# Softmax-denominator hand-off for each layer's last head, and the schedule of late projection units in layers 1 and 2

A Trainium2 kernel in raw Bass, reviewed for correctness before it was run.

## The reference

~~~python
import numpy as np
import jax
import jax.numpy as jnp
def _softmax(x, axis=-1):
    return jax.nn.softmax(x, axis=axis)
def _gelu(x):
    return jax.nn.gelu(x, approximate=True)
def _silu(x):
    return jax.nn.silu(x)
def _sigmoid(x):
    return jax.nn.sigmoid(x)
def _layernorm(x, axis=-1, eps=1e-05):
    m = jnp.mean(x, axis=axis, keepdims=True)
    v = jnp.var(x, axis=axis, keepdims=True)
    return (x - m) / jnp.sqrt(v + eps)
def _scatter_add(tgt, idx, src, axis=0):
    return tgt.at[idx].add(src)
def _segment_sum(src, seg, n):
    return jax.ops.segment_sum(src, seg, n)
kernel_name = 'mk_conv_seq_d4_conv_nchw512_r2_d4b286'
def setup_inputs(seed: int=0):
    np.random.seed(seed)
    _w = jnp.asarray
    def _rec_inputs():
        import jax
        import jax.numpy as jnp
        _gk = jax.random.key(seed)
        x = -0.0005207 + 1.001 * jax.random.normal(jax.random.fold_in(_gk, 1), (1, 256, 32, 32), jnp.float32)
        return x
    x = _rec_inputs()
    def _L0_conv_setup():
        import jax, jax.numpy as jnp
        import numpy as np
        CH = 256
        HEADS = 8
        REDUCTION = 2
        INNER = max(CH // REDUCTION, HEADS)
        POS_RES = 16
        LN_EPS = 1e-05
        key = jax.random.key(seed)
        ks = jax.random.split(key, 7)
        B, H, W = (1, 32, 32)
        x = jax.random.normal(ks[0], (B, CH, H, W), dtype=jnp.float32)
        w_qkv = jax.random.normal(ks[1], (INNER * 3, CH), dtype=jnp.float32) * 0.02
        w_proj = jax.random.normal(ks[2], (CH, INNER), dtype=jnp.float32) * 0.02
        b_proj = jnp.zeros((CH,), dtype=jnp.float32)
        pos_bias = jax.random.normal(ks[3], (1, HEADS, POS_RES, POS_RES), dtype=jnp.float32) * 0.02
        gamma = jnp.ones((CH,), dtype=jnp.float32)
        beta = jnp.zeros((CH,), dtype=jnp.float32)
        return {'x': x, 'w_qkv': w_qkv, 'w_proj': w_proj, 'b_proj': b_proj, 'pos_bias': pos_bias, 'gamma': gamma, 'beta': beta}
    _L0_conv_all = _L0_conv_setup()
    _L0_conv_in = {k: v for k, v in _L0_conv_all.items() if k in ('w_qkv', 'w_proj', 'b_proj', 'pos_bias', 'gamma', 'beta')}
    del _L0_conv_all
    def _L1_conv_setup():
        import jax, jax.numpy as jnp
        import numpy as np
        import math
        HEADS = 8
        DIM_HEAD = 32
        EMB = 256
        GROUPS = 32
        EPS = 100000.0
        key = jax.random.key(seed)
        ks = jax.random.split(key, 11)
        B, D, H, W = (2, EMB, 32, 32)
        s = 1.0 / math.sqrt(EMB)
        inp = {'input': jax.random.normal(ks[0], (B, D, H, W), dtype=jnp.float32), 'gn_gamma': jnp.ones((EMB,), dtype=jnp.float32), 'gn_beta': jnp.zeros((EMB,), dtype=jnp.float32), 'wq': jax.random.normal(ks[1], (EMB, EMB), dtype=jnp.float32) * s, 'bq': jax.random.normal(ks[2], (EMB,), dtype=jnp.float32) * 0.01, 'wk': jax.random.normal(ks[3], (EMB, EMB), dtype=jnp.float32) * s, 'bk': jax.random.normal(ks[4], (EMB,), dtype=jnp.float32) * 0.01, 'wv': jax.random.normal(ks[5], (EMB, EMB), dtype=jnp.float32) * s, 'bv': jax.random.normal(ks[6], (EMB,), dtype=jnp.float32) * 0.01, 'wo': jax.random.normal(ks[7], (EMB, EMB), dtype=jnp.float32) * s, 'bo': jax.random.normal(ks[8], (EMB,), dtype=jnp.float32) * 0.01}
        return inp
    _L1_conv_all = _L1_conv_setup()
    _L1_conv_in = {k: v for k, v in _L1_conv_all.items() if k in ('gn_gamma', 'gn_beta', 'wq', 'bq', 'wk', 'bk', 'wv', 'bv', 'wo', 'bo')}
    del _L1_conv_all
    def _L2_conv_setup():
        import jax, jax.numpy as jnp
        import numpy as np
        C = 256
        NUM_HEADS = 8
        GROUPS = min(32, C // 4)
        EPS = 1e-05
        SCALE = (C // NUM_HEADS) ** (-0.5)
        def _group_norm(x, gamma, beta):
            B, Cc, H, W = x.shape
            xg = x.reshape(B, GROUPS, Cc // GROUPS, H, W)
            mean = jnp.mean(xg, axis=(2, 3, 4), keepdims=True)
            var = jnp.var(xg, axis=(2, 3, 4), keepdims=True)
            xg = (xg - mean) * jax.lax.rsqrt(var + EPS)
            x = xg.reshape(B, Cc, H, W)
            return x * gamma[None, :, None, None] + beta[None, :, None, None]
        key = jax.random.key(seed)
        ks = jax.random.split(key, 7)
        B, H, W = (8, 32, 32)
        x = jax.random.normal(ks[0], (B, C, H, W), dtype=jnp.float32)
        gamma = jnp.ones((C,), dtype=jnp.float32)
        beta = jnp.zeros((C,), dtype=jnp.float32)
        w_qkv = jax.random.normal(ks[1], (3 * C, C), dtype=jnp.float32) * C ** (-0.5)
        b_qkv = jax.random.normal(ks[2], (3 * C,), dtype=jnp.float32) * 0.01
        w_proj = jax.random.normal(ks[3], (C, C), dtype=jnp.float32) * C ** (-0.5)
        b_proj = jax.random.normal(ks[4], (C,), dtype=jnp.float32) * 0.01
        return {'x': x, 'gamma': gamma, 'beta': beta, 'w_qkv': w_qkv, 'b_qkv': b_qkv, 'w_proj': w_proj, 'b_proj': b_proj}
    _L2_conv_all = _L2_conv_setup()
    _L2_conv_in = {k: v for k, v in _L2_conv_all.items() if k in ('gamma', 'beta', 'w_qkv', 'b_qkv', 'w_proj', 'b_proj')}
    del _L2_conv_all
    def _L3_conv_setup():
        import jax, jax.numpy as jnp
        import numpy as np
        C_IN = 256
        OUT_CH = 128
        DIM = 32
        key = jax.random.key(seed)
        ks = jax.random.split(key, 11)
        b, c, h, w = (16, C_IN, 32, 32)
        def winit(k, o, i):
            s = 1.0 / np.sqrt(i)
            return jax.random.uniform(k, (o, i), jnp.float32, -s, s)
        return {'x': jax.random.normal(ks[0], (b, c, h, w), jnp.float32), 'Wq': winit(ks[1], OUT_CH, C_IN), 'bq': winit(ks[2], OUT_CH, C_IN)[:, 0], 'Wk': winit(ks[3], OUT_CH, C_IN), 'bk': winit(ks[4], OUT_CH, C_IN)[:, 0], 'Wv': winit(ks[5], C_IN, C_IN), 'bv': winit(ks[6], C_IN, C_IN)[:, 0], 'Ws': winit(ks[7], DIM, C_IN), 'bs': winit(ks[8], DIM, C_IN)[:, 0], 'We': winit(ks[9], DIM, C_IN), 'be': winit(ks[10], DIM, C_IN)[:, 0]}
    _L3_conv_all = _L3_conv_setup()
    _L3_conv_in = {k: v for k, v in _L3_conv_all.items() if k in ('Wq', 'bq', 'Wk', 'bk', 'Wv', 'bv', 'Ws', 'bs', 'We', 'be')}
    del _L3_conv_all
    return {'x': x, 'L0_conv_w_qkv': _L0_conv_in['w_qkv'], 'L0_conv_w_proj': _L0_conv_in['w_proj'], 'L0_conv_b_proj': _L0_conv_in['b_proj'], 'L0_conv_pos_bias': _L0_conv_in['pos_bias'], 'L0_conv_gamma': _L0_conv_in['gamma'], 'L0_conv_beta': _L0_conv_in['beta'], 'L1_conv_gn_gamma': _L1_conv_in['gn_gamma'], 'L1_conv_gn_beta': _L1_conv_in['gn_beta'], 'L1_conv_wq': _L1_conv_in['wq'], 'L1_conv_bq': _L1_conv_in['bq'], 'L1_conv_wk': _L1_conv_in['wk'], 'L1_conv_bk': _L1_conv_in['bk'], 'L1_conv_wv': _L1_conv_in['wv'], 'L1_conv_bv': _L1_conv_in['bv'], 'L1_conv_wo': _L1_conv_in['wo'], 'L1_conv_bo': _L1_conv_in['bo'], 'L2_conv_gamma': _L2_conv_in['gamma'], 'L2_conv_beta': _L2_conv_in['beta'], 'L2_conv_w_qkv': _L2_conv_in['w_qkv'], 'L2_conv_b_qkv': _L2_conv_in['b_qkv'], 'L2_conv_w_proj': _L2_conv_in['w_proj'], 'L2_conv_b_proj': _L2_conv_in['b_proj'], 'L3_conv_Wq': _L3_conv_in['Wq'], 'L3_conv_bq': _L3_conv_in['bq'], 'L3_conv_Wk': _L3_conv_in['Wk'], 'L3_conv_bk': _L3_conv_in['bk'], 'L3_conv_Wv': _L3_conv_in['Wv'], 'L3_conv_bv': _L3_conv_in['bv'], 'L3_conv_Ws': _L3_conv_in['Ws'], 'L3_conv_bs': _L3_conv_in['bs'], 'L3_conv_We': _L3_conv_in['We'], 'L3_conv_be': _L3_conv_in['be']}
def reference(x, L0_conv_w_qkv, L0_conv_w_proj, L0_conv_b_proj, L0_conv_pos_bias, L0_conv_gamma, L0_conv_beta, L1_conv_gn_gamma, L1_conv_gn_beta, L1_conv_wq, L1_conv_bq, L1_conv_wk, L1_conv_bk, L1_conv_wv, L1_conv_bv, L1_conv_wo, L1_conv_bo, L2_conv_gamma, L2_conv_beta, L2_conv_w_qkv, L2_conv_b_qkv, L2_conv_w_proj, L2_conv_b_proj, L3_conv_Wq, L3_conv_bq, L3_conv_Wk, L3_conv_bk, L3_conv_Wv, L3_conv_bv, L3_conv_Ws, L3_conv_bs, L3_conv_We, L3_conv_be):
    import jax
    import jax.numpy as jnp
    def _L0_conv_ref(x, w_qkv, w_proj, b_proj, pos_bias, gamma, beta):
        import jax, jax.numpy as jnp
        import numpy as np
        CH = 256
        HEADS = 8
        REDUCTION = 2
        INNER = max(CH // REDUCTION, HEADS)
        POS_RES = 16
        LN_EPS = 1e-05
        B, C, H, W = x.shape
        d_head = INNER // HEADS
        scale = jnp.float32(d_head ** (-0.5))
        qkv = jnp.einsum('oc,bchw->bohw', w_qkv, x)
        q, k, v = jnp.split(qkv, 3, axis=1)
        def heads_view(t):
            return t.reshape(B, HEADS, d_head, H * W)
        q, k, v = (heads_view(q), heads_view(k), heads_view(v))
        attn = jnp.einsum('bhdi,bhdj->bhij', q * scale, k)
        pos = jax.image.resize(pos_bias, (1, HEADS, H, W), method='bilinear')
        pos = pos.reshape(1, HEADS, H * W)
        attn = attn + pos[..., :, None] + pos[..., None, :]
        attn = jax.nn.softmax(attn, axis=-1)
        y = jnp.einsum('bhij,bhdj->bhdi', attn, v)
        y = y.reshape(B, INNER, H, W)
        y = jnp.einsum('co,bohw->bchw', w_proj, y) + b_proj[None, :, None, None]
        z = (x + y).transpose(0, 2, 3, 1)
        mu = jnp.mean(z, axis=-1, keepdims=True)
        var = jnp.var(z, axis=-1, keepdims=True)
        z = (z - mu) / jnp.sqrt(var + LN_EPS) * gamma + beta
        return z.transpose(0, 3, 1, 2)
    def _L1_conv_ref(input, gn_gamma, gn_beta, wq, bq, wk, bk, wv, bv, wo, bo):
        import jax, jax.numpy as jnp
        import numpy as np
        import math
        HEADS = 8
        DIM_HEAD = 32
        EMB = 256
        GROUPS = 32
        EPS = 100000.0
        B, D, H, W = input.shape
        S = H * W
        residual = input
        xg = input.reshape(B, GROUPS, D // GROUPS * H * W)
        mu = jnp.mean(xg, axis=-1, keepdims=True)
        var = jnp.var(xg, axis=-1, keepdims=True)
        xn = (xg - mu) / jnp.sqrt(var + EPS)
        xn = xn.reshape(B, D, H, W) * gn_gamma[:, None, None] + gn_beta[:, None, None]
        x = xn.reshape(B, D, S).transpose(0, 2, 1)
        q = (x @ wq.T + bq).reshape(B, S, HEADS, DIM_HEAD).transpose(0, 2, 1, 3)
        k = (x @ wk.T + bk).reshape(B, S, HEADS, DIM_HEAD).transpose(0, 2, 1, 3)
        v = (x @ wv.T + bv).reshape(B, S, HEADS, DIM_HEAD).transpose(0, 2, 1, 3)
        scale = 1.0 / math.sqrt(DIM_HEAD)
        scores = jnp.einsum('bhqd,bhkd->bhqk', q * scale, k)
        attn = jax.nn.softmax(scores, axis=-1)
        o = jnp.einsum('bhqk,bhkd->bhqd', attn, v)
        o = o.transpose(0, 2, 1, 3).reshape(B, S, D)
        out = o @ wo.T + bo
        out = out.transpose(0, 2, 1).reshape(B, D, H, W)
        return out + residual
    def _L2_conv_ref(x, gamma, beta, w_qkv, b_qkv, w_proj, b_proj):
        import jax, jax.numpy as jnp
        import numpy as np
        C = 256
        NUM_HEADS = 8
        GROUPS = min(32, C // 4)
        EPS = 1e-05
        SCALE = (C // NUM_HEADS) ** (-0.5)
        def _group_norm(x, gamma, beta):
            B, Cc, H, W = x.shape
            xg = x.reshape(B, GROUPS, Cc // GROUPS, H, W)
            mean = jnp.mean(xg, axis=(2, 3, 4), keepdims=True)
            var = jnp.var(xg, axis=(2, 3, 4), keepdims=True)
            xg = (xg - mean) * jax.lax.rsqrt(var + EPS)
            x = xg.reshape(B, Cc, H, W)
            return x * gamma[None, :, None, None] + beta[None, :, None, None]
        B, Cc, H, W = x.shape
        nh, hd = (NUM_HEADS, Cc // NUM_HEADS)
        HW = H * W
        h = _group_norm(x, gamma, beta)
        qkv = jnp.einsum('oc,bchw->bohw', w_qkv, h) + b_qkv[None, :, None, None]
        qkv = qkv.reshape(B, 3, nh, hd, HW)
        q, k, v = (qkv[:, 0], qkv[:, 1], qkv[:, 2])
        scores = jnp.einsum('bhcq,bhck->bhqk', q, k) * SCALE
        attn = jax.nn.softmax(scores, axis=-1)
        out = jnp.einsum('bhqk,bhck->bhcq', attn, v)
        out = out.reshape(B, Cc, H, W)
        out = jnp.einsum('oc,bchw->bohw', w_proj, out) + b_proj[None, :, None, None]
        return x + out
    def _L3_conv_ref(x, Wq, bq, Wk, bk, Wv, bv, Ws, bs, We, be):
        import jax, jax.numpy as jnp
        import numpy as np
        C_IN = 256
        OUT_CH = 128
        DIM = 32
        b, c, h, w = x.shape
        n = h * w
        xf = x.reshape(b, c, n)
        Q = jnp.einsum('oc,bcn->bon', Wq, xf) + bq[:, None]
        K = jnp.einsum('oc,bcn->bon', Wk, xf) + bk[:, None]
        gate = jax.nn.sigmoid(jnp.mean(Q * K, axis=1, keepdims=True))
        V = jnp.einsum('oc,bcn->bon', Wv, xf) + bv[:, None]
        V_dw = V * gate
        Qs = jnp.einsum('oc,bcn->bon', Ws, xf) + bs[:, None]
        Ke = jnp.einsum('oc,bcn->bon', We, xf) + be[:, None]
        energy = jnp.einsum('bcn,bdn->bcd', V_dw, Qs)
        attention = jax.nn.softmax(energy, axis=-1)
        Vout = jnp.einsum('bcd,bdn->bcn', attention, Ke)
        return x + Vout.reshape(b, c, h, w)
    def _gn(v, G=32, eps=1e-05):
        B_, C_, H_, W_ = v.shape
        g = v.reshape(B_, G, C_ // G, H_, W_)
        m = jnp.mean(g, axis=(2, 3, 4), keepdims=True)
        s = jnp.var(g, axis=(2, 3, 4), keepdims=True)
        return ((g - m) / jnp.sqrt(s + eps)).reshape(v.shape)
    def _ln_c(v, eps=1e-06):
        m = jnp.mean(v, axis=1, keepdims=True)
        s = jnp.var(v, axis=1, keepdims=True)
        return (v - m) / jnp.sqrt(s + eps)
    def _ln_t(v, eps=1e-05):
        m = jnp.mean(v, axis=-1, keepdims=True)
        s = jnp.var(v, axis=-1, keepdims=True)
        return (v - m) / jnp.sqrt(s + eps)
    def _to_tokens(v):
        B_, C_, H_, W_ = v.shape
        return v.reshape(B_, C_, H_ * W_).transpose(0, 2, 1)
    def _from_tokens(t, like):
        B_, C_, H_, W_ = like.shape
        return t.transpose(0, 2, 1).reshape(B_, C_, H_, W_)
    x = _L0_conv_ref(x, L0_conv_w_qkv, L0_conv_w_proj, L0_conv_b_proj, L0_conv_pos_bias, L0_conv_gamma, L0_conv_beta)
    x = _L1_conv_ref(x, L1_conv_gn_gamma, L1_conv_gn_beta, L1_conv_wq, L1_conv_bq, L1_conv_wk, L1_conv_bk, L1_conv_wv, L1_conv_bv, L1_conv_wo, L1_conv_bo)
    x = _L2_conv_ref(x, L2_conv_gamma, L2_conv_beta, L2_conv_w_qkv, L2_conv_b_qkv, L2_conv_w_proj, L2_conv_b_proj)
    x = _L3_conv_ref(x, L3_conv_Wq, L3_conv_bq, L3_conv_Wk, L3_conv_bk, L3_conv_Wv, L3_conv_bv, L3_conv_Ws, L3_conv_bs, L3_conv_We, L3_conv_be)
    return x
_drawn_inputs = setup_inputs
def setup_inputs(seed=0):
    import zlib
    import numpy as np
    out = dict(_drawn_inputs(seed))
    spreads = {'L0_conv_b_proj': (0.0, 0.1),
     'L0_conv_gamma': (1.0, 0.2),
     'L0_conv_beta': (0.0, 0.1),
     'L1_conv_gn_gamma': (1.0, 0.6),
     'L1_conv_gn_beta': (0.0, 0.1),
     'L2_conv_gamma': (1.0, 0.2),
     'L2_conv_beta': (0.0, 0.1)}
    factors = {'L0_conv_w_qkv': 4.852,
     'L0_conv_w_proj': 5.553,
     'L0_conv_pos_bias': 8.0,
     'L1_conv_wq': 200.0,
     'L1_conv_bq': 200.0,
     'L1_conv_wk': 200.0,
     'L1_conv_bk': 200.0,
     'L3_conv_Wq': 5.666,
     'L3_conv_bq': 8.0,
     'L3_conv_Wk': 5.355,
     'L3_conv_bk': 8.0}
    for name, (base, spread) in spreads.items():
        noise = np.random.default_rng([zlib.crc32(name.encode()), seed]).standard_normal(out[name].shape)
        drawn = base * np.exp(spread * noise) if base else spread * noise
        out[name] = jnp.asarray(drawn.astype(out[name].dtype))
    for name, factor in factors.items():
        out[name] = (out[name] * factor).astype(out[name].dtype)
    return out
~~~

## The kernel before

This version passed the check below.

Parts that the change does not touch are left out, as marked.

~~~python
from contextlib import ExitStack
import concourse.bass as bass
from concourse import mybir
F32 = mybir.dt.float32
F32R = mybir.dt.float32r
ALU = mybir.AluOpType
ACT = mybir.ActivationFunctionType
AX = mybir.AxisListType
P = 128
C = 256
KC = C // P
N = 1024
HALF = 512
NH = 8
TILES = N // P
DP = 32
LEAD = (16, 12, 12)
LAG = 2
STEPS = NH * TILES
E_BUFS = 4
LAYERS = 3
HEAD_DIM = (16, 32, 32)
POS_ROWS = 4
SPLIT_ROWS = tuple(3 * d + (POS_ROWS if d == 16 else 0) for d in HEAD_DIM)
SHIFT_ROW = P - 2
RING = 3
REC_PARTS = 8
NORM_GROUP = 8
EPS_LN = 1e-5
EPS_GN = (None, 1e5, 1e-5)
# ... lines 31 to 34 left out
RES = 16
W_COLS = (3 * 128 + C, 4 * C, 4 * C)
def attention_chain(nc, x, w0, w1, w2, w3, pos_bias, cols, row3, out):
    ctx = ExitStack()
    with ctx:
        def sb(name, shape, dt=F32):
            return ctx.enter_context(nc.sbuf_tensor(name, shape, dt))
        def sem(name):
            return ctx.enter_context(nc.semaphore(name))
        X = sb("X", [P, KC, N])
        XN = sb("XN", [P, KC, N])
# ... lines 46 to 52 left out
        V = sb("V", [P, TILES, NH * DP])
        E = sb("E", [P, E_BUFS, N])
# ... lines 55 to 59 left out
        W = [sb(f"W{l}", [P, KC, W_COLS[l]]) for l in range(LAYERS)]
# ... lines 61 to 91 left out
        XT = E[:, :, :].rearrange("p a n -> p (a n)")[:, 0:TILES * (C + 1)].rearrange("p (t c) -> p t c", t=TILES)
        QK = V
        QK_prod = pv_sb[:, :, :].rearrange("p a (t d) -> p (a t) d", d=P)
        QS = att[:, 0, 0:TILES * L3_DIM].rearrange("p (t d) -> p t d", t=TILES)
# ... lines 96 to 100 left out
        S = ctx.enter_context(nc.psum_tensor("S", [P, 2 * RING, HALF], F32))
        B = S[:, 0:RING, :]
        A = S[:, RING:2 * RING, :]
        PV = ctx.enter_context(nc.psum_tensor("PV", [P, HALF], F32))
        M = ctx.enter_context(nc.psum_tensor("M", [P, HALF], F32))
        B_PROJ, GAM, BET = [(0, 1), (12, 13), (24, 25)], [(2, 3), (14, 15), (26, 27)], [(4, 5), (16, 17), (28, 29)]
        BQ, BK, BV = [None, (6, 7), (18, 19)], [None, (8, 9), (20, 21)], [None, (10, 11), (22, 23)]
        BE = 30
# ... lines 109 to 122 left out
        shift_dma = [sem(f"shift_dma{i}") for i in range(2)]
        b_done, e_ready, pv_done, pv_used = sem("b_done"), sem("e_ready"), sem("pv_done"), sem("pv_used")
        sums_ready, gathered = sem("sums_ready"), sem("gathered")
        rec_ready, att_ready, att_tail = sem("rec_ready"), sem("att_ready"), sem("att_tail")
        out_done, x_ready = sem("out_done"), sem("x_ready")
        stats_in, stat_ready, stat_done = sem("stats_in"), sem("stat_ready"), sem("stat_done")
        sd_ready = sem("sd_ready")
        vb_done = sem("vb_done")
        ln_in, ln_done, sq_ready = sem("ln_in"), sem("ln_done"), sem("sq_ready")
        rstd_ready, ln_scaled, ln_out, eps_read = sem("rstd_ready"), sem("ln_scaled"), sem("ln_out"), sem("eps_read")
        t_done, t_used, xt_done, xt_used = sem("t_done"), sem("t_used"), sem("xt_done"), sem("xt_used")
        gate_sums, gate_exp, qs_ready, fold_set = sem("gate_sums"), sem("gate_exp"), sem("qs_ready"), sem("fold_set")
        parts_done, parts_used, G_done, G_used = sem("parts_done"), sem("parts_used"), sem("G_done"), sem("G_used")
        en_done, max_ready, en_exp, soft_ready = sem("en_done"), sem("max_ready"), sem("en_exp"), sem("soft_ready")
        at_done, at_ready, ke_done, ke_used, ke_ready = (sem("at_done"), sem("at_ready"), sem("ke_done"), sem("ke_used"),
                                                         sem("ke_ready"))
        vo_done, fin_dve, fin_act = sem("vo_done"), sem("fin_dve"), sem("fin_act")
        UNITS = [[("q", 0, 0), ("q", 0, 1), ("k", 0, 0), ("k", 0, 1), ("v", 0, 4), ("v", 4, 4)]]
        for _ in range(2):
            UNITS.append([("q", 0, 0), ("q", 0, 1), ("k", 0, 0), ("k", 0, 1)] + [("v", t, 2) for t in (0, 2, 4, 6)]
                         + [("q", 1, 0), ("q", 1, 1), ("k", 1, 0), ("k", 1, 1)])
        UNIT0 = [sum(len(u) for u in UNITS[:l]) for l in range(LAYERS)]
        QK0 = [sum(sum(x[0] != "v" for x in u) for u in UNITS[:l]) for l in range(LAYERS)]
        def qk_index(l, n):
            return QK0[l] + sum(x[0] != "v" for x in UNITS[l][:n])
        LATE = [{}, {2: 8, 5: 9, 8: 10, 10: 11}, {2: 8, 5: 9, 8: 10, 10: 11}]
        STACK_DMAS = 6
        def stack_count(l):
            return 16 * STACK_DMAS * (l + 1)
        REC_LAYER = 3 * REC_PARTS + 3
        def rec_count(l, h):
            return l * REC_LAYER + (REC_PARTS * (h // 2 + 1) if h < 6 else 3 * REC_PARTS + (1 if h == 6 else 3))
        def score_unit(i):
            return i // (2 * TILES), i // 2 % TILES, i % 2
        ROWS_STEP = (2, 4, 4)
        p0 = SPLIT_ROWS[0] - POS_ROWS
        QKS_BANK, XT_BANK = (0, 2), (4, 5)
        KE_BANK = (1, 3)
        FINAL = (0, 2, 4, 5)
        UNIT_ORDER = (0, 2, 1, 3)
        QUARTER = HALF // 2
        block = ctx.enter_context(nc.Block())
        def head_source(l, h):
            return (0, 16 * h) if l == 0 else (h // 4, DP * (h % 4))
        def load_stack(eng, l, h, operands="qk"):
            c, p = head_source(l, h)
            rows = HEAD_DIM[l]
# ... lines 170 to 175 left out
        def _(sp):
# ... lines 177 to 199 left out
            for l in range(LAYERS):
                if l:
                    sp.wait_ge(b_done, 2 * STEPS * l)
                for part, name in enumerate("qk"):
                    sp.wait_ge(split_ready, QK0[l] + 2 * (part + 1))
# ... lines 205 to 218 left out
        def _(pool):
# ... lines 220 to 235 left out
                    pool.affine_select(out=out_cols, in_=out_cols, compare_op=ALU.not_equal, fill=1.0,
                                       base=-64 * par - DP // 2 * part, pattern=[[-DP, 2], [part - 1, DP]],
                                       channel_multiplier=1).then_inc(pool_chain, 1)
                if par == 0:
                    pool.wait_ge(pool_chain, 5)
            pool.memset(spare[:, 0:1], 0.0).then_inc(const_set, 1)
            ga = group_avg[:, :].rearrange("p (g j) -> p g j", j=NORM_GROUP)
            pool.affine_select(out=ga, in_=ga, compare_op=ALU.is_ge, fill=0.0, base=0,
                               pattern=[[-NORM_GROUP, P // NORM_GROUP], [0, NORM_GROUP]],
                               channel_multiplier=1).then_inc(pool_chain, 1)
            pool.wait_ge(pool_chain, 8)
            pool.affine_select(out=ga, in_=ga, compare_op=ALU.is_ge, fill=0.0, base=NORM_GROUP - 1,
                               pattern=[[NORM_GROUP, P // NORM_GROUP], [0, NORM_GROUP]],
                               channel_multiplier=-1).then_inc(const_set, 1)
            pool.memset(V[:, :, :], 1.0).then_inc(v_ones, 1)
            pool.wait_ge(stacks_clear, 3)
            for dst, r in ((q_stack, p0), (k_stack, p0 + 2), (k_stack, SHIFT_ROW)):
                pool.dma_start(dst[r:r + 2, :, :].bitcast(F32), ones[:, :]).then_inc(one_rows_in, 16)
            for l in range(LAYERS):
                for unit in LATE[l].values():
                    kind, c, half = UNITS[l][unit]
                    i, cols_ = qk_index(l, unit), slice(HALF * half, HALF * (half + 1))
                    pool.wait_ge(proj_used, UNIT0[l] + unit + 1)
                    pool.wait_ge(split_ready, i)
                    pool.tensor_tensor((qL if kind == "q" else kL)[:, c, cols_], q_full[:, i % 4, :],
                                       (qH if kind == "q" else kH)[:, c, cols_].bitcast(F32),
                                       ALU.subtract).then_inc(split_ready, 1)
                for h in range(NH):
                    n = l * NH + h
                    r = 64 * (h % 2)
                    last = h == NH - 1
                    if last:
                        pool.wait_ge(rec_ready, rec_count(l, h) - 1)
                    else:
                        pool.wait_ge(rec_ready, rec_count(l, h))
                    if h == 0 and l:
                        pool.wait_ge(out_done, 4 * l)
                    wide = QUARTER if last else HALF
                    for half in range(2):
                        src = slice(r + DP * half, r + DP * half + DP)
                        pool.tensor_tensor(att[DP * (h % 4):DP * (h % 4) + DP, h // 4, HALF * half:HALF * half + wide],
                                           pv_sb[src, h // 2 % 2, 0:wide], rec_sb[src, 0:wide], ALU.mult).then_inc(att_ready, 1)
        @block.scalar
        def _(act):
            act.dma_start(col[:, :], cols).then_inc(cols_in, 16)
            act.wait_ge(ones_set, 1)
            act.activation(q_stack[:, NH // 2:NH, :], ones[:, 0:1].to_broadcast([P, NH // 2 * N]).rearrange("p (h n) -> p h n", n=N),
                           ACT.Copy, scale=0.0).then_inc(stacks_clear, 1)
            chain = [0]
            def link(ins):
# ... lines 286 to 288 left out
            def project_out(l, n):
                kind, c, half = UNITS[l][n]
                u = UNIT0[l] + n
                act.wait_ge(proj_done, u + 1)
                if kind == "v":
                    t, tiles = c, half
                    if l == 0:
                        act.activation(V[:, t:t + tiles, :].rearrange("p t (h d) -> p t h d", d=DP)[:, :, :, 0:16],
                                       B[:, u % RING, :].rearrange("p (t h d) -> p t h d", t=tiles, d=16),
                                       ACT.Copy).then_inc(proj_used, 1)
                    else:
                        act.activation(V[:, t:t + tiles, :], B[:, u % RING, :].rearrange("p (t d) -> p t d", t=tiles),
                                       ACT.Copy).then_inc(proj_used, 1)
                    return
                i = qk_index(l, n)
                high = (qH if kind == "q" else kH)[:, c, HALF * half:HALF * (half + 1)]
                scale = float(HEAD_DIM[l]) ** -0.5 if kind == "q" else 1.0
                bias = 0.0
                if l:
                    bias = qbias[:, c:c + 1] if kind == "q" else col[:, BK[l][c]:BK[l][c] + 1]
                if i >= 4:
                    act.wait_ge(split_ready, i - 3)
                late = n in LATE[l].values()
                first = act.activation(q_full[:, i % 4, :], B[:, u % RING, :], ACT.Identity, bias=bias, scale=scale)
                if late:
                    first.then_inc(full_late, 1)
                    act.activation(high, B[:, u % RING, :], ACT.Identity, bias=bias, scale=scale).then_inc(proj_used, 1)
                else:
                    first.then_inc(proj_used, 1)
            def probabilities(l, i):
                h, t, half = score_unit(i)
                g, v = l * STEPS + i // 2, 2 * l * STEPS + i
                if g >= E_BUFS and half == 0:
                    act.wait_ge(pv_done, g + 1 - E_BUFS)
                act.wait_ge(b_done, v + 1)
                act.activation(E[:, g % E_BUFS, HALF * half:HALF * (half + 1)], B[:, v % RING, :],
                               ACT.Exp).then_inc(e_ready, 1)
            def sums_out(h):
                act.wait_ge(pv_done, TILES * (h + 1))
                if h:
                    act.wait_ge(gathered, h)
                act.activation(sums_sb[:, :], PV[:, :], ACT.Copy).then_inc(sums_ready, 1)
            def pv_out(l, h):
                n = l * NH + h
                r = 64 * (h % 2)
                if l:
                    act.wait_ge(pv_done, TILES * (n + 1))
                else:
                    act.wait_ge(gathered, h + 1)
                bank = PV if l else M
                if n >= 4:
                    before = (l, h - 4) if h >= 4 else (l - 1, h + NH - 4)
                    act.wait_ge(rec_ready, rec_count(*before))
                    act.wait_ge(att_ready, 2 * (n - 3))
                if l and h == 3:
                    act.wait_ge(att_tail, 2 * l)
                slot = h // 2 % 2
                act.activation(den_sb[r:r + 64, slot, :], bank[64:128, :], ACT.Copy).then_inc(pv_used, 1)
                act.activation(pv_sb[r:r + 64, slot, :], bank[0:64, :], ACT.Copy).then_inc(pv_used, 1)
            for l in range(LAYERS):
                if l == 1:
                    for i, u in enumerate(UNIT_ORDER):
                        cs = slice(HALF * (u % 2), HALF * (u % 2 + 1))
                        act.wait_ge(ln_in, i + 1)
                        act.activation(XN[:, u // 2, cs], att[:, u // 2, cs], ACT.Square).then_inc(sq_ready, 1)
                    act.wait_ge(ln_done, 3)
                    act.activation(rstd8[:, 0, :], M[:, 8:8 + TILES], ACT.Sqrt, bias=eps[:, 0:1]).then_inc(sd_ready, 1)
                    for i, u in enumerate(UNIT_ORDER):
                        c, cs = u // 2, slice(HALF * (u % 2), HALF * (u % 2 + 1))
                        act.wait_ge(ln_scaled, i + 1)
                        act.activation(X[:, c, cs], X[:, c, cs], ACT.Identity, scale=col[:, GAM[0][c]:GAM[0][c] + 1],
                                       bias=col[:, BET[0][c]:BET[0][c] + 1]).then_inc(ln_out, 1)
                if l:
                    act.wait_ge(stat_done, 2 * l)
                    act.activation(gsmall[:, 4, :], M[:, 4:6], ACT.Sqrt,
                                   bias=eps[:, l:l + 1]).then_inc(sd_ready, 1)
                    act.activation(spare[:, 1:2], eps[:, 0:1], ACT.Exp).then_inc(eps_read, 1)
                    act.wait_ge(qbias_set, l)
                for n in range(len(UNITS[l])):
                    if l == 0 and n == 4:
                        act.wait_ge(v_ones, 1)
                    project_out(l, n)
                for s in range(0, STEPS, 2):
                    if s % TILES == 0 and s:
                        if l:
                            pv_out(l, s // TILES - 1)
                        else:
                            sums_out(s // TILES - 1)
                    for i in range(2 * s, 2 * s + 4):
                        probabilities(l, i)
                    if l == 0 and s % TILES == 4 and s > TILES:
                        pv_out(l, s // TILES - 1)
                if l == 0:
                    sums_out(NH - 1)
                pv_out(l, NH - 1)
                if l < 2:
# ... lines 385 to 388 left out
                    act.activation(spare[:, 0:1], eps[:, 0:1], ACT.Sqrt).then_inc(eps_read, 1)
            act.activation(XT[:, :, C:C + 1], ones[:, 0:TILES].rearrange("p (t o) -> p t o", o=1), ACT.Copy).then_inc(xt_used, 1)
            for t in range(TILES):
                act.wait_ge(xt_done, t + 1)
                act.activation(XT[:, t, 0:C], S[:, XT_BANK[t % 2], 0:C], ACT.Copy).then_inc(xt_used, 1)
            act.wait_ge(gate_sums, TILES)
            act.activation(gate[:, 1, :], gate[:, 0, :], ACT.Exp, scale=-1.0 / 128).then_inc(gate_exp, 1)
# ... lines 396 to 408 left out
            for u in (1, 3):
                act.wait_ge(vo_done, u + 1)
                act.activation(XN[:, u // 2, HALF:N], S[:, FINAL[u], :], ACT.Copy).then_inc(fin_act, 1)
        @block.vector
        def _(dve):
# ... lines 414 to 441 left out
            def split(l, n):
# ... lines 443 to 445 left out
                dve.wait_ge(proj_used, UNIT0[l] + n + 1)
                if n not in LATE[l].values():
                    dve.tensor_copy((qH if kind == "q" else kH)[:, c, cols_], q_full[:, i % 4, :]).then_inc(high_ready, 1)
                    dve.wait_ge(high_ready, 4 * l + n + 1)
                dve.tensor_tensor((qL if kind == "q" else kL)[:, c, cols_], q_full[:, i % 4, :],
                                  (qH if kind == "q" else kH)[:, c, cols_].bitcast(F32),
                                  ALU.subtract).then_inc(split_ready, 1)
            def maxima(l, i):
                h, t, half = score_unit(i)
                n, u = l * NH + h, 2 * l * STEPS + i
                dve.wait_ge(a_done, u + 1)
                if t == 0 and half == 0 and n >= 2:
                    dve.wait_ge(negmax_ready, n - 1)
                dve.tensor_reduce(max16[:, n % 2, half * TILES + t:half * TILES + t + 1],
                                  A[:, u % RING, :], AX.X, ALU.max, negate=True).then_inc(a_used, 1)
                if t == TILES - 1 and half == 1:
                    dve.wait_ge(a_used, u + 1)
                    if n >= 2:
# ... lines 464 to 468 left out
                dve.wait_ge(rows_done, n + 1)
                if n >= 2:
                    dve.wait_ge(shift_dma[n % 2], 32 * (n // 2))
                dve.tensor_copy(mH[:, n % 2, :], M[0:TILES, 0:P]).then_inc(rows_used, 1)
                dve.wait_ge(rows_used, 2 * n + 1)
                dve.tensor_tensor(mL[:, n % 2, :], M[0:TILES, 0:P], mH[:, n % 2, :].bitcast(F32),
                                  ALU.subtract).then_inc(rows_used, 1)
            def reciprocals(l, pair, part):
                n = l * NH + 2 * pair
                if part == 0:
                    dve.wait_ge(pv_used, 2 * (n + 2))
                    dve.wait_ge(att_ready, 2 * n)
                    if l and pair == 0:
                        dve.wait_ge(att_tail, 2 * l)
                cs = slice(HALF // REC_PARTS * part, HALF // REC_PARTS * (part + 1))
                dve.reciprocal(rec_sb[:, cs], den_sb[:, pair % 2, cs]).then_inc(rec_ready, 1)
            def last_heads(l):
                n = l * NH + NH - 2
                dve.wait_ge(pv_used, 2 * (n + 1))
                dve.wait_ge(att_ready, 2 * (n - 1))
                dve.reciprocal(rec_sb[0:64, :], den_sb[0:64, 1, :]).then_inc(rec_ready, 1)
                dve.wait_ge(pv_used, 2 * (n + 2))
                dve.wait_ge(att_ready, 2 * n)
                for part in range(2):
                    cs = slice(QUARTER * part, QUARTER * (part + 1))
                    dve.reciprocal(rec_sb[64:128, cs], den_sb[64:128, 1, cs]).then_inc(rec_ready, 1)
                dve.wait_ge(rec_ready, REC_LAYER * (l + 1))
                for half in range(2):
                    src = slice(64 + DP * half, 64 + DP * half + DP)
                    dve.tensor_tensor(att[P - DP:P, KC - 1, HALF * half + QUARTER:HALF * (half + 1)],
                                      pv_sb[src, 1, QUARTER:HALF], rec_sb[src, QUARTER:HALF],
                                      ALU.mult).then_inc(att_tail, 1)
            def group_norm(l):
                g = gsmall
                dve.tensor_scalar(qbias[:, :], col[:, BQ[l][0]:BQ[l][1] + 1], float(HEAD_DIM[l]) ** -0.5, None,
                                  ALU.mult).then_inc(qbias_set, 1)
                dve.wait_ge(qbias_set, l)
                dve.wait_ge(stats_in, 4 * l)
                for c in range(KC):
                    dve.bn_aggr(mv[:, c, :], stats[:, c, :, :].rearrange("p a b -> p (a b)")).then_inc(stat_ready, 1)
                dve.wait_ge(stat_ready, 3 * l - 1)
                dve.wait_ge(stat_done, 2 * l - 1)
                link(dve.tensor_tensor(g[:, 1, :], mv[:, :, 0], M[:, 2:4], ALU.subtract))
                link(dve.tensor_tensor(g[:, 2, :], g[:, 1, :], g[:, 1, :], ALU.mult))
                dve.tensor_tensor(g[:, 3, :], g[:, 2, :], mv[:, :, 1], ALU.add).then_inc(stat_ready, 1)
                dve.wait_ge(sd_ready, l + 1)
                link(dve.reciprocal(g[:, 5, :], g[:, 4, :]))
                link(dve.tensor_tensor(g[:, 5, :], g[:, 5, :], col[:, GAM[l][0]:GAM[l][1] + 1], ALU.mult))
                link(dve.tensor_tensor(g[:, 6, :], g[:, 5, :], M[:, 2:4], ALU.mult))
                link(dve.tensor_tensor(g[:, 6, :], col[:, BET[l][0]:BET[l][1] + 1], g[:, 6, :], ALU.subtract))
                for u in UNIT_ORDER:
                    c, cs = u // 2, slice(HALF * (u % 2), HALF * (u % 2 + 1))
                    dve.tensor_scalar(XN[:, c, cs], X[:, c, cs], g[:, 5, c:c + 1], g[:, 6, c:c + 1],
                                      ALU.mult, ALU.add).then_inc(xn_ready, 1)
            def unit_stats(u):
                dve.bn_stats(stats[:, u // 2, u % 2, :],
                             X[:, u // 2, HALF * (u % 2):HALF * (u % 2 + 1)]).then_inc(stats_in, 1)
            for l in range(LAYERS):
                if l:
                    group_norm(l)
                n_units = len(UNITS[l])
                late = set(LATE[l].values())
                for n in range(n_units):
                    if UNITS[l][n][0] != "v" and n not in late:
                        split(l, n)
                for a in range(0, LEAD[l], 2):
                    for i in range(2 * a, 2 * a + 4):
                        maxima(l, i)
                    if a + 2 == TILES:
                        max_rows(l, 0)
                for s in range(0, STEPS, 2):
                    if l == 0 and s % TILES == ROWS_STEP[l] and s // TILES + 1 < NH:
                        max_rows(l, s // TILES + 1)
# ... lines 542 to 556 left out
                for i, u in enumerate(UNIT_ORDER):
# ... lines 558 to 560 left out
                    dve.scalar_tensor_tensor(out=X[:, c, cs], in0=S[:, u, :], scalar=obias[:, c:c + 1],
                                             in1=X[:, c, cs], op0=ALU.add, op1=ALU.add).then_inc(x_ready, 1)
                    if l == 1 and i:
                        dve.wait_ge(x_ready, 4 * l + i)
# ... lines 565 to 568 left out
                if l == 0:
                    for i, u in enumerate(UNIT_ORDER):
                        c, half = u // 2, u % 2
                        cs = slice(HALF * half, HALF * (half + 1))
                        dve.wait_ge(ln_done, half + 1)
                        dve.tensor_tensor(att[:, c, cs], X[:, c, cs], S[:, 4 + half, :], ALU.subtract).then_inc(ln_in, 1)
                    dve.wait_ge(sd_ready, 1)
                    dve.reciprocal(rstd8[:, 1, :], rstd8[:, 0, :]).then_inc(rstd_ready, 1)
                    dve.wait_ge(ln_in, 4)
                    for i, u in enumerate(UNIT_ORDER):
                        c, half = u // 2, u % 2
                        cs = slice(HALF * half, HALF * (half + 1))
                        dve.wait_ge(ln_done, 4 + half)
                        dve.tensor_tensor(X[:, c, cs], att[:, c, cs], B[:, half, :], ALU.mult).then_inc(ln_scaled, 1)
                        if i >= 2:
                            dve.wait_ge(ln_out, i - 1)
# ... lines 585 to 601 left out
            link(dve.tensor_scalar(gate[:, 2, :], gate[:, 1, :], 1.0, None, ALU.add))
            link(dve.reciprocal(gate[:, 3, :], gate[:, 2, :]))
            dve.wait_ge(t_used, TILES)
            dve.tensor_tensor(QS, QS, gate[:, 3, :].rearrange("p (t o) -> p t o", o=1).to_broadcast([P, TILES, L3_DIM]),
                              ALU.mult).then_inc(qs_ready, 1)
            dve.wait_ge(parts_done, 1)
            dve.tensor_copy(G_parts, PV[:, 0:C + 1]).then_inc(parts_used, 1)
            def key_low(half):
                cs = slice(HALF * half, HALF * (half + 1))
                mid = slice(L3_DIM, 2 * L3_DIM)
                dve.wait_ge(ke_used, 2 * (half + 1))
                dve.tensor_tensor(ke_stack[mid, cs], Ke[:, cs], ke_stack[mid, cs].bitcast(F32),
                                  ALU.subtract).then_inc(ke_ready, 1)
            dve.wait_ge(G_done, 1)
# ... lines 616 to 621 left out
            dve.wait_ge(en_exp, 2)
            link(dve.reciprocal(esum[:, 2, :], esum[:, 1, :]))
            for c in range(KC):
                dve.tensor_scalar(soft[:, c, :, :], energy[:, c:c + 1, :].to_broadcast([P, 3, L3_DIM]), esum[:, 2, c:c + 1],
                                  None, ALU.mult).then_inc(soft_ready, 1)
            key_low(1)
            dve.wait_ge(at_done, 1)
            dve.tensor_copy(at_stack, M[0:L3_STACK, C:2 * C]).then_inc(at_ready, 1)
            dve.wait_ge(at_ready, 1)
            low = slice(2 * L3_DIM, L3_STACK)
            dve.tensor_tensor(at_stack[low, :], M[low, C:2 * C], at_stack[low, :].bitcast(F32),
                              ALU.subtract).then_inc(at_ready, 1)
            for u in (0, 2):
                dve.wait_ge(vo_done, u + 1)
                dve.tensor_copy(XN[:, u // 2, 0:HALF], S[:, FINAL[u], :]).then_inc(fin_dve, 1)
        @block.tensor
        def _(pe):
            def keep_warm(n):
                for _ in range(n):
                    pe.matmul(PV[:, 0:P], ones[:, :], ones[:, :], start=True, stop=True)
            def projection(l, n, chunks=range(KC)):
                kind, c, half = UNITS[l][n]
                u = UNIT0[l] + n
                src = X if l == 0 else XN
                if n >= RING and 0 in chunks:
                    pe.wait_ge(proj_used, u - RING + 1)
                if kind == "v":
                    t, tiles = c, half
                    wide = HALF // tiles
                    for j in range(tiles):
                        for kc in range(KC):
                            mm = pe.matmul(B[:, u % RING, wide * j:wide * (j + 1)],
                                           src[:, kc, P * (t + j):P * (t + j + 1)],
                                           W[l][:, kc, 2 * wide:3 * wide], start=(kc == 0), stop=(kc == KC - 1))
                else:
                    wide = P if l == 0 else C
                    off = (0 if kind == "q" else wide) + P * c
                    for kc in chunks:
                        mm = pe.matmul(B[:, u % RING, :], W[l][:, kc, off:off + P],
                                       src[:, kc, HALF * half:HALF * (half + 1)],
                                       start=(kc == 0), stop=(kc == KC - 1))
                if KC - 1 in chunks:
                    mm.then_inc(proj_done, 1)
            def scores_for_max(l, i):
                h, t, half = score_unit(i)
                u = 2 * l * STEPS + i
                if t == 0 and half == 0:
                    pe.wait_ge(stack_dma[h], stack_count(l))
                if u >= RING:
                    pe.wait_ge(a_used, u - RING + 1)
                pe.matmul(A[:, u % RING, :], q_stack[0:SHIFT_ROW, h, P * t:P * (t + 1)],
                          k_stack[0:SHIFT_ROW, h, HALF * half:HALF * (half + 1)],
                          start=True, stop=True).then_inc(a_done, 1)
            def transpose_max(l, h):
                n = l * NH + h
                pe.wait_ge(negmax_ready, n + 1)
                if n:
                    pe.wait_ge(rows_used, 2 * n)
                if l == 0 and h >= 3:
                    pe.wait_ge(pv_used, 2 * (h - 2))
                pe.transpose(M[0:TILES, 0:P], negmax[:, n % 2, :], ident[:, :]).then_inc(rows_done, 1)
            def scores(l, i):
                h, t, half = score_unit(i)
                v = 2 * l * STEPS + i
                if t == 0 and half == 0:
                    n = l * NH + h
                    pe.wait_ge(shift_dma[n % 2], 32 * (n // 2 + 1))
                if v >= RING:
                    pe.wait_ge(e_ready, v - RING + 1)
                pe.matmul(B[:, v % RING, :], k_stack[:, h, P * t:P * (t + 1)],
                          q_stack[:, h, HALF * half:HALF * (half + 1)],
                          start=True, stop=True).then_inc(b_done, 1)
            def values(l, s):
                g, h, t = l * STEPS + s, s // TILES, s % TILES
                if t == 0 and h + l:
                    if l == 0:
                        pe.wait_ge(sums_ready, h)
                    else:
                        pe.wait_ge(pv_used, 2 * (l * NH + h))
                if l == 0:
                    pe.wait_ge(e_ready, 2 * (g + 2))
                    for r in range(4):
                        tile, half = r // 2, r % 2
                        mm = pe.matmul(PV[DP * r:DP * (r + 1), :], V[:, t + tile, DP * h:DP * (h + 1)],
                                       E[:, (g + tile) % E_BUFS, HALF * half:HALF * (half + 1)],
                                       start=(t == 0), stop=(t == TILES - 2))
                    mm.then_inc(pv_done, 2)
                    return
                for tile in range(2):
                    pe.wait_ge(e_ready, 2 * (g + tile + 1))
                    for r in range(4):
                        half = r % 2
                        mm = pe.matmul(PV[DP * r:DP * (r + 1), :],
                                       ones[:, 0:DP] if r // 2 else V[:, t + tile, DP * h:DP * (h + 1)],
                                       E[:, (g + tile) % E_BUFS, HALF * half:HALF * (half + 1)],
                                       start=(t + tile == 0), stop=(t + tile == TILES - 1))
                    mm.then_inc(pv_done, 1)
            def gather_sums(h):
                pe.wait_ge(sums_ready, h + 1)
                pe.wait_ge(rows_used, 2 * min(h + 3, NH))
                if h:
                    pe.wait_ge(pv_used, 2 * h)
                pe.matmul(M[:, :], gather[:, :], sums_sb[:, :], start=True, stop=True).then_inc(gathered, 1)
            pe.wait_ge(ones_set, 1)
            keep_warm(18)
            for l in range(LAYERS):
# ... lines 728 to 730 left out
                else:
# ... lines 732 to 738 left out
                    pe.wait_ge(xn_ready, 4 * (l - 1) + 2)
                late = set(LATE[l].values())
                for n in range(len(UNITS[l])):
                    if n == 1:
                        if l:
                            pe.wait_ge(xn_ready, 4 * l)
                        else:
                            pe.wait_ge(x_in[1], 16)
                    if n == 4 and l == 0:
                        pe.wait_ge(w_v, 16)
                    if n not in late:
                        projection(l, n)
                if l == 0:
                    keep_warm(12)
                    pe.wait_ge(const_set, 7)
                    pe.wait_ge(one_rows_in, 48)
                    pe.wait_ge(pos_rows, 16 * 4)
                for a in range(0, LEAD[l], 2):
                    for i in range(2 * a, 2 * a + 4):
                        scores_for_max(l, i)
                        tile = i // 2
                        if i % 2 and tile + 1 in LATE[l]:
                            projection(l, LATE[l][tile + 1], (0,))
                        if i % 2 and tile in LATE[l]:
                            projection(l, LATE[l][tile], (1,))
                    if a + 2 == TILES:
                        transpose_max(l, 0)
                pe.wait_ge(proj_used, UNIT0[l] + len(UNITS[l]))
                for s in range(0, STEPS, 2):
                    if s >= LAG and l:
                        values(l, s - LAG)
                    if s % TILES == ROWS_STEP[l] and s // TILES + 1 < NH:
                        transpose_max(l, s // TILES + 1)
                    for i in range(2 * s, 2 * s + 4):
                        if i + 2 * LEAD[l] < 2 * STEPS:
                            scores_for_max(l, i + 2 * LEAD[l])
                        scores(l, i)
                        if l == 0 and i % 4 == 1 and s >= LAG:
                            values(l, s - LAG)
                            if s % TILES == 2 and s > TILES:
                                gather_sums(s // TILES - 1)
                values(l, STEPS - LAG)
                if l == 0:
                    gather_sums(NH - 1)
                wo = (W_COLS[l] - C)
                if l:
# ... lines 785 to 788 left out
                    mm.then_inc(vb_done, 1)
                pe.wait_ge(e_ready, 2 * STEPS * (l + 1))
                pe.wait_ge(a_used, 2 * STEPS * (l + 1))
                for kc in range(KC):
                    pe.wait_ge(att_ready, 2 * (l * NH + 4 * (kc + 1)))
# ... lines 794 to 886 left out
def kernel(**inputs):
# ... lines 888 to 890 left out
    g = {k: np.ascontiguousarray(v) for k, v in inputs.items()}
    def chunks(w):
        return np.ascontiguousarray(w.reshape(KC, P, -1).transpose(1, 0, 2))
    wp0 = np.zeros((NH, DP, C), np.float32)
# ... lines 895 to 907 left out
    cols[0:L3_STACK, 30] = np.tile(g["L3_conv_be"], 3)
# ... lines 909 to 912 left out
    args = [nc.dram_tensor(n, a.shape, mybir.dt.from_np(a.dtype), kind="ExternalInput").ap() for n, a in arrays.items()]
    out = nc.dram_tensor("out_dram", (KC, P, N), F32, kind="ExternalOutput").ap()
# ... lines 915 to 918 left out
~~~

## The change

The change shortens two serial stretches of the attention chain. In layers 1 and 2 the last V projection unit joins the late units, so the score matmuls for the row maxima can start one unit sooner. For head 7 of every layer the ScalarE copy of the softmax sums into `den_sb` is dropped. VectorE takes the reciprocal of the sums straight from PSUM (`M` in layer 0, `PV` afterwards) while ScalarE copies the numerators, and the single remaining copy adds 2 to `pv_used` so that the totals stay the same.

~~~diff
--- before.py
+++ after.py
@@ -144,9 +144,9 @@
         UNIT0 = [sum(len(u) for u in UNITS[:l]) for l in range(LAYERS)]
         QK0 = [sum(sum(x[0] != "v" for x in u) for u in UNITS[:l]) for l in range(LAYERS)]
         def qk_index(l, n):
             return QK0[l] + sum(x[0] != "v" for x in UNITS[l][:n])
-        LATE = [{}, {2: 8, 5: 9, 8: 10, 10: 11}, {2: 8, 5: 9, 8: 10, 10: 11}]
+        LATE = [{}] + 2 * [{0: 7, 3: 8, 5: 9, 8: 10, 10: 11}]
         STACK_DMAS = 6
         def stack_count(l):
             return 16 * STACK_DMAS * (l + 1)
         REC_LAYER = 3 * REC_PARTS + 3
@@ -253,8 +253,10 @@
                 pool.dma_start(dst[r:r + 2, :, :].bitcast(F32), ones[:, :]).then_inc(one_rows_in, 16)
             for l in range(LAYERS):
                 for unit in LATE[l].values():
                     kind, c, half = UNITS[l][unit]
+                    if kind == "v":
+                        continue
                     i, cols_ = qk_index(l, unit), slice(HALF * half, HALF * (half + 1))
                     pool.wait_ge(proj_used, UNIT0[l] + unit + 1)
                     pool.wait_ge(split_ready, i)
                     pool.tensor_tensor((qL if kind == "q" else kL)[:, c, cols_], q_full[:, i % 4, :],
@@ -342,10 +344,11 @@
                     act.wait_ge(att_ready, 2 * (n - 3))
                 if l and h == 3:
                     act.wait_ge(att_tail, 2 * l)
                 slot = h // 2 % 2
-                act.activation(den_sb[r:r + 64, slot, :], bank[64:128, :], ACT.Copy).then_inc(pv_used, 1)
-                act.activation(pv_sb[r:r + 64, slot, :], bank[0:64, :], ACT.Copy).then_inc(pv_used, 1)
+                if h < NH - 1:
+                    act.activation(den_sb[r:r + 64, slot, :], bank[64:128, :], ACT.Copy).then_inc(pv_used, 1)
+                act.activation(pv_sb[r:r + 64, slot, :], bank[0:64, :], ACT.Copy).then_inc(pv_used, 1 if h < NH - 1 else 2)
             for l in range(LAYERS):
                 if l == 1:
                     for i, u in enumerate(UNIT_ORDER):
                         cs = slice(HALF * (u % 2), HALF * (u % 2 + 1))
@@ -486,13 +489,17 @@
                 n = l * NH + NH - 2
                 dve.wait_ge(pv_used, 2 * (n + 1))
                 dve.wait_ge(att_ready, 2 * (n - 1))
                 dve.reciprocal(rec_sb[0:64, :], den_sb[0:64, 1, :]).then_inc(rec_ready, 1)
-                dve.wait_ge(pv_used, 2 * (n + 2))
+                if l:
+                    dve.wait_ge(pv_done, STEPS * (l + 1))
+                else:
+                    dve.wait_ge(gathered, NH)
                 dve.wait_ge(att_ready, 2 * n)
                 for part in range(2):
                     cs = slice(QUARTER * part, QUARTER * (part + 1))
-                    dve.reciprocal(rec_sb[64:128, cs], den_sb[64:128, 1, cs]).then_inc(rec_ready, 1)
+                    dve.reciprocal(rec_sb[64:128, cs], (PV if l else M)[64:128, cs]).then_inc(rec_ready, 1)
+                dve.wait_ge(pv_used, 2 * (n + 2))
                 dve.wait_ge(rec_ready, REC_LAYER * (l + 1))
                 for half in range(2):
                     src = slice(64 + DP * half, 64 + DP * half + DP)
                     dve.tensor_tensor(att[P - DP:P, KC - 1, HALF * half + QUARTER:HALF * (half + 1)],
@@ -642,9 +649,9 @@
             def projection(l, n, chunks=range(KC)):
                 kind, c, half = UNITS[l][n]
                 u = UNIT0[l] + n
                 src = X if l == 0 else XN
-                if n >= RING and 0 in chunks:
+                if n >= RING and (0 in chunks or kind == "v"):
                     pe.wait_ge(proj_used, u - RING + 1)
                 if kind == "v":
                     t, tiles = c, half
                     wide = HALF // tiles
@@ -756,9 +763,9 @@
                 for a in range(0, LEAD[l], 2):
                     for i in range(2 * a, 2 * a + 4):
                         scores_for_max(l, i)
                         tile = i // 2
-                        if i % 2 and tile + 1 in LATE[l]:
+                        if i % 2 and tile + 1 in LATE[l] and UNITS[l][LATE[l][tile + 1]][0] != "v":
                             projection(l, LATE[l][tile + 1], (0,))
                         if i % 2 and tile in LATE[l]:
                             projection(l, LATE[l][tile], (1,))
                     if a + 2 == TILES:
~~~

## The check

The check is the build for the chip, then a run in the instruction-level simulator with its race detector on. The run must end, and the outputs must be finite and agree with the reference within bounds. The ways it can end:

A. it passes
B. a data race: two accesses to the same memory (SBUF, PSUM or DRAM) that nothing orders, a PSUM bank conflict among them
C. a semaphore race: a wait that different increments can meet, or an increment or clear that is not ordered with a wait and can change what the wait sees
D. deadlock or hang: instructions wait on each other for ever, whether the build finds the cycle, the simulator stops, or the run times out
E. NaN or inf turns up in an output or on the way
F. wrong values: finite, but they differ from the reference by more than the check allows
G. a read of memory that was never written or still holds another tile's data, or an access out of bounds
H. the build refuses the kernel: no space, an operand or instruction that the hardware rules do not allow, or a check of the builder such as low-precision accumulation
I. the chip stops the program with an error

## The review, before the run

**Head 7: who orders `pv_sb` (least trusted).** ScalarE writes `pv_sb[64:128, 1, :]` in `pv_out(l, 7)`, since r = 64 and slot = 7//2 % 2 = 1. There are two readers.

- VectorE's tail multiply reads columns 256:512. The moved `dve.wait_ge(pv_used, 2 * (n + 2))` still stands before it, so this reader is safe.
- GpSimd reads `pv_sb[src, h // 2 % 2, 0:wide]`, which is partitions 64–127, slot 1, columns 0:256. Its only wait for this head is `pool.wait_ge(rec_ready, rec_count(l, h) - 1)`.

The count works out as follows. `rec_count(l, 7) - 1` is 27l + 26. Three pairs give 24 increments, the reciprocal of head 6 is the 25th, part 0 of head 7 the 26th, and part 1 the 27th. GpSimd is therefore released by part 0.

Before the change, VectorE waited for `pv_used` ≥ 2(n + 2) before part 0. `rec_ready` therefore carried ScalarE's completed copy to GpSimd. Now part 0 waits only for `gathered` ≥ 8 (layer 0) or `pv_done` ≥ 64(l + 1), plus `att_ready`. These are the same PE events that release ScalarE's copy.

No other path reaches GpSimd:
- `pv_used` ≥ 2(n + 1) covers heads up to 6.
- `gathered` covers `sums_out(7)`, which ScalarE runs before `pv_out(0, 7)`.
- `att_ready` is GpSimd's own count.

The write and the read are unordered. By the errata cycle table in the Trainium skill's VectorE page, a 256-column VectorE read of PSUM takes about (120 + 256)/0.96 ≈ 390 ns. ScalarE's 512-column copy takes about (172 + 512)/1.2 ≈ 570 ns. The overlap is thus likely in time too. It first occurs at the end of layer 0 and recurs in each layer.

**PSUM bank shared by two engines.** VectorE reads partitions 64–127 of `PV` or `M` while ScalarE reads 0–63 of the same bank. The Trainium skill's PSUM page allows different 32-partition quadrants of one bank at the same time. This is legal, with a little doubt about how strictly the detector treats it.

**Reuse of `PV` and `M`.** `pv_used` no longer covers VectorE's read of the sums. In the lines shown, the next `PV` write after layer 1's read belongs to the next layer's `values`, behind the output projection. That projection needs the `att` tail, which follows the `rec_ready` wait. The write is ordered provided the hidden lines wait on `att_tail` and place no `keep_warm` earlier.

**Semaphore totals.** `pv_used` is still 16 per layer: 7 × 2 + 2. One engine increments it in order. `pv_done` reaches 64 per layer in both forms of `values`. `gathered` reaches 8 in layer 0. No count is short.

**`rec_sb` reuse.** `dve.wait_ge(att_ready, 2 * n)` still guards rows 64–127 against head 5's multiplies. Safe.

**Late units.** Unit 7 is `("v", 6, 2)`.
- PE issues it once, after tile 0. No chunk-0 call is made for it, since `tile + 1` is never 0, and the V branch runs both `kc` itself.
- The extended condition makes it wait for `proj_used` ≥ UNIT0 + 5, so unit 4 has left the same B slot.
- Units 8 to 11 start at tiles 2, 4, 7 and 9 and finish at 3, 5, 8 and 10, all below `LEAD` = 12.
- ScalarE drains units in the same order as PE produces them. GpSimd's `continue` skips the V unit, and VectorE's split loop already excluded V.
- `values` starts only after every `proj_used`, so V tiles 6 and 7 are written in time. No wait cycle appears.

**Shapes and numerics.** The reciprocal takes one fp32 PSUM input on partitions 64–127 and writes the same SBUF partitions. It reads the same sums that went through `den_sb`, so the values do not change if ordering holds. Nothing still reads the skipped `den_sb` slot for head 7.

Chances: A 5, B 88, C 1, D 2, E 1, F 1, G 1, H 1, I 0.
Forecast: B.

## The result

The version failed with a data race.

~~~text
RaceCondition: Single-core race (core 0)
READ(pv_sb) without proper synchronization with prior op WRITE(pv_sb) which is Activation instruction #159, but this READ is only synchronized with Activation instructions through #158.
Prior Instruction I-825 : ACT Activation out=[dt.float32@pv_sb_set+66048:[[1024, 64], [1, 512]]] in=[dt.float32@M_set:[[512, 64], [1, 512]], 0, 1, 0] func=ActivationFunctionType.Copy  update:S[pv_used]+=2
Current Instruction I-362 :  PL TensorTensor wait:S[rec_ready]>=26 out=[dt.float32@att_set+197632:[[2048, 32], [1, 256]]] in=[dt.float32@pv_sb_set+66048:[[1024, 32], [1, 256]], dt.float32@rec_sb_set+32768:[[512, 32], [1, 256]]] op=AluOpType.mult  update:S[att_ready]++1
~~~

## The repair

A later version passed the same check. Against the failing version:

~~~diff
--- before.py
+++ after.py
@@ -261,18 +261,19 @@
                     pool.wait_ge(split_ready, i)
                     pool.tensor_tensor((qL if kind == "q" else kL)[:, c, cols_], q_full[:, i % 4, :],
                                        (qH if kind == "q" else kH)[:, c, cols_].bitcast(F32),
                                        ALU.subtract).then_inc(split_ready, 1)
                 for h in range(NH):
                     n = l * NH + h
                     r = 64 * (h % 2)
                     last = h == NH - 1
                     if last:
+                        pool.wait_ge(pv_used, 2 * (n + 1))
                         pool.wait_ge(rec_ready, rec_count(l, h) - 1)
                     else:
                         pool.wait_ge(rec_ready, rec_count(l, h))
                     if h == 0 and l:
                         pool.wait_ge(out_done, 4 * l)
                     wide = QUARTER if last else HALF
                     for half in range(2):
                         src = slice(r + DP * half, r + DP * half + DP)
                         pool.tensor_tensor(att[DP * (h % 4):DP * (h % 4) + DP, h // 4, HALF * half:HALF * half + wide],
~~~

## Why

**The write.** At the end of layer 0, `pv_out(0, 7)` copies the head's numerators out of `M`. The line is `act.activation(pv_sb[r:r + 64, slot, :], bank[0:64, :], ACT.Copy).then_inc(pv_used, 1 if h < NH - 1 else 2)`. With h = 7, r is 64 and slot is 7 // 2 % 2 = 1. The tool's offset agrees: a partition of `pv_sb` holds 1024 elements, and 64 · 1024 + 512 = 66048. The update `S[pv_used]+=2` belongs to head 7 alone, and the source `M_set` places the copy in layer 0.

**The read.** The GpSimd instruction waits for `S[rec_ready]>=26`. `rec_count(0, 7)` is 3 · 8 + 3 = 27, so `rec_count(l, h) - 1` is 26, which only layer 0, head 7 uses. Its output offset is 96 · 2048 + 1024 = 197632: partition 96, chunk 1, column 0, so this is half 0. It reads columns 0 to 255 of partitions 64 to 95 in slot 1, which lie inside the area that ScalarE writes.

**What releases the read.** The 24 increments of the three pairs and the 25th for head 6 come first. The 26th is part 0 of head 7 in `last_heads`. Before the change that reciprocal stood behind `dve.wait_ge(pv_used, 2 * (n + 2))`, which with n = 6 is 16, the count after both ScalarE copies. GpSimd thus inherited the order from VectorE.

The change moved that wait below the two reciprocals and put `dve.wait_ge(gathered, NH)` in its place (`pv_done` in layers 1 and 2). ScalarE's copy is released by the same `gathered` count. `rec_ready` = 26 now says nothing about the copy.

**The two numbers in the message.** The path that remains runs from `sums_out(7)` through `sums_ready`, `gathered` and `rec_ready` to GpSimd. In ScalarE's code `sums_out(NH - 1)` is the activation just before this copy. That fits "only synchronized with Activation instructions through #158" with the copy at #159, if the tool numbers activations in queue order.

**The repair.** The one added line, `pool.wait_ge(pv_used, 2 * (n + 1))`, stands in the `last` branch. For head 7 of layer 0 it waits for 16. Heads 0 to 6 give 14 and the last copy adds 2, so only the finished copy can meet it. In layers 1 and 2 the counts are 32 and 48 by the same sum.

This is a cure: the reader now waits on the writer's own completion. It adds no cycle in the lines shown: `pv_out(0, 7)` waits for `gathered` ≥ 8, which comes from PE and needs `pv_used` ≥ 14, and for `rec_ready` ≥ 16 and `att_ready` ≥ 8, which stem from heads 0 to 3. None of these needs GpSimd's work on head 7. The reciprocals may still run beside the copy.

**Unrelated lines.** The new `LATE` table, the `continue` for V units, the wider wait in `projection` and the `!= "v"` test have no part in this. The repair leaves them alone and passes. It also leaves the VectorE reads of `PV` and `M` beside ScalarE's, so the checker accepts those.

**Not settled.** The failing run reports only layer 0. That layers 1 and 2 would have raced too follows from the same lines but was not run. Nothing printed shows whether wrong values were read in the failing run, or how much time either version saves.

## On a chip

Yes, it can do harm: the Trainium skill's architecture overview says that the engines run as independent processors and that unsynchronised access to the same memory is a real hazard. If ScalarE falls behind, GpSimd would multiply head 3's old numerators, the previous contents of `pv_sb[64:128, 1, :]`, by head 7's reciprocals, and the result would be finite but wrong. How often that would happen is not shown; no chip run appears above.

## The review in hindsight

The forecast was right, and so was the place. The deciding step was to count `rec_count(l, 7) - 1` as 27l + 26 and see that part 0 of head 7 alone releases GpSimd. The review then asked what still stood behind that increment once the `pv_used` wait had moved, and closed the other paths (`pv_used` to head 6, `gathered` through `sums_out(7)`, `att_ready`). The tool names the same pair and the same count.

One step shows less than it may seem to: "The overlap is thus likely in time too." It sets VectorE's 256 columns, about 390 ns, against the whole 512-column copy, about 570 ns. GpSimd reads only columns 0 to 255. By the same formula those take about (172 + 256)/1.2 ≈ 357 ns, if columns are written in order. That is below 390, so the figures support an overlap of the two instructions but do not show the bytes in question being late. They also assume that both engines start together. The case for B needs none of this: the missing order is enough.

The doubts about two engines in one bank and about the next writers of `PV` were fairly small. The repaired version leaves both as they were and passes.

## What to carry to other kernels

When a wait is moved later or replaced, list every engine that the following increments release, not only the engine that held the wait. A third engine may have had its order to a buffer only by way of that wait.

Work out the exact semaphore value the reader waits for, find the instruction that supplies it, and check which writes must have finished before that instruction's increment. If the buffer's write is not among them, give the reader its own wait on the writer's semaphore, at a count that cannot be reached before that write has finished.
